# A change to a kernel

A Trainium2 kernel in raw Bass. Each change is traced through the code before it is run; then its result is given, and at the end why.

## The inputs

From the reference program:

~~~python
kernel_name = 'mk_xattn_seq_d2_seqx_r4_f9a3ee'
~~~

The reference program's inputs, by name, type and shape:

~~~text
x: float32 [128, 128, 256]
ctx_1024: float32 [128, 128, 256]
mask_1x1xSxS2_fk1: float32 [1, 1, 128, 128]
mask_Bx1x1xS2_fk0: float32 [128, 1, 1, 128]
L0_xattn_mask: float32 [256, 256]
L0_xattn_wq: float32 [128, 16, 3]
L0_xattn_wk: float32 [128, 16, 3]
L0_xattn_wv: float32 [128, 16, 3]
L0_xattn_gamma: float32 [128]
L0_xattn_beta: float32 [128]
L1_xattn_mha1_wq: float32 [256, 256]
L1_xattn_mha1_bq: float32 [256]
L1_xattn_mha1_wk: float32 [256, 256]
L1_xattn_mha1_bk: float32 [256]
L1_xattn_mha1_wv: float32 [256, 256]
L1_xattn_mha1_bv: float32 [256]
L1_xattn_mha1_wo: float32 [256, 256]
L1_xattn_mha1_bo: float32 [256]
L1_xattn_mha2_wq: float32 [256, 256]
L1_xattn_mha2_bq: float32 [256]
L1_xattn_mha2_wk: float32 [256, 256]
L1_xattn_mha2_bk: float32 [256]
L1_xattn_mha2_wv: float32 [256, 256]
L1_xattn_mha2_bv: float32 [256]
L1_xattn_mha2_wo: float32 [256, 256]
L1_xattn_mha2_bo: float32 [256]
L1_xattn_ffn_w1: float32 [256, 1024]
L1_xattn_ffn_b1: float32 [1024]
L1_xattn_ffn_w2: float32 [1024, 256]
L1_xattn_ffn_b2: float32 [256]
L1_xattn_ln1_g: float32 [256]
L1_xattn_ln1_b: float32 [256]
L1_xattn_ln2_g: float32 [256]
L1_xattn_ln2_b: float32 [256]
L1_xattn_ln3_g: float32 [256]
L1_xattn_ln3_b: float32 [256]
~~~

## The kernel

This version passes the check below. Parts that the changes do not touch are left out, as marked.

~~~python
import itertools
from contextlib import ExitStack
import concourse.bass as bass
from concourse import mybir
F32 = mybir.dt.float32
BF16 = mybir.dt.bfloat16
F32R = mybir.dt.float32r
ALU = mybir.AluOpType
ACT = mybir.ActivationFunctionType
P = 128
D = 16
TILES = 4
TOK = TILES * P
CHUNKS = 16
HI, MID, LO = range(3)
SLOTS = [(HI, HI), (HI, MID), (HI, LO), (MID, HI), (MID, MID), (LO, HI)]
STACK = len(SLOTS) * D
# ... lines 18 to 20 left out
PLANS = (
    dict(
# ... lines 23 to 28 left out
        pool_steps={'add': (7, 1), 'power': (8, 1)},
# ... lines 30 to 41 left out
    dict(
# ... lines 43 to 45 left out
        dve_steps={'recip': (6, 2), 'merge': (6, 2), 'add': (8, 2), 'stats': (9, 0), 'moments': (9, 1)},
# ... lines 47 to 64 left out
    dict(
# ... lines 66 to 68 left out
        dve_steps={'recip': (5, 1), 'merge': (5, 2), 'low': (7, 1), 'add': (8, 1), 'stats': (8, 1), 'moments': (9, 0), 'epsilon': (9, 1)},
# ... lines 70 to 89 left out
        self.k, self.par = k, par
# ... lines 91 to 96 left out
def wait(eng, sem, value):
    if isinstance(value, int) and value <= 0:
        return
    eng.wait_ge(sem, value)
def iterations(nc, eng, n, before, after, body):
    for t in range(-before, n + after):
        body(Unit(t // 2, t % 2))
def play(nc, eng, n, before, program, started, ahead, overlap, ahead_starts, lag):
# ... lines 105 to 118 left out
    iterations(nc, eng, n, before, 1, body)
# ... lines 120 to 156 left out
def upper(values):
    return values.bitcast(BF16)[:, 1::2]
def constants(nc, top, mid, l0, io, c):
    def sb(name, shape, dt=F32):
        c[name] = top.enter_context(nc.sbuf_tensor(name, shape, dt))
        return c[name]
# ... lines 163 to 168 left out
    L = io["x"].shape[2]
# ... lines 170 to 174 left out
    rows = {n: sb(n, [P, L]) for n in ("ln2_g", "ln2_b")}
# ... lines 176 to 186 left out
    rows.update({n: sb_mid(n, [P, L]) for n in ("ln1_g", "ln1_b", "mha1_bo")})
# ... lines 188 to 196 left out
    rows.update({n: sb_l0(n, [P, L]) for n in ("mha2_bo", "ffn_b2")})
    conv = {n: sb_l0(f"conv_{n}", [P, 3, P]) for n in "qkv"}
# ... lines 199 to 221 left out
    late_loads += [(t[:, :], io[n].partition_broadcast(P)) for n, t in rows.items()]
# ... lines 223 to 254 left out
    def expand_taps(dve, n):
        i = "qkv".index(n)
        if i == 0:
            dve.wait_ge(pool_setup, IDENT)
            nc.vector.tensor_reduce(group_of[:, :], ident[:, :].rearrange("p (g o) -> p g o", o=D),
                                    op=ALU.add, axis=mybir.AxisListType.X).then_inc(expanded, 1)
            dve.wait_ge(expanded, 1)
            dve.wait_ge(taps_in, 16 * 3)
        for tap in range(3):
            out = conv[n][:, tap, :].rearrange("p (g o) -> p g o" if n == "v" else "p (o g) -> p g o", o=D)
            nc.vector.tensor_tensor(out, taps[n][:, tap, :].unsqueeze(1).to_broadcast([P, P // D, D]),
                                    group_of[:, :].unsqueeze(2).to_broadcast([P, P // D, D]), ALU.mult
                                    ).then_inc(expanded, 1)
    def prepare_masks(dve):
# ... lines 269 to 275 left out
        nc.vector.tensor_tensor(mask0t_parts[:, 1, :, :], mask0t[:, :, :], mask0t_parts[:, 0, :, :], ALU.subtract
                                ).then_inc(masks_ready, 1)
    def prepare_late(dve):
# ... lines 279 to 286 left out
        nc.vector.tensor_copy(pad_parts[:, 0, :], upper(pad[:, :])).then_inc(late_done, 1)
        nc.vector.tensor_tensor(pad_rest[:, :], pad[:, :], upper(pad[:, :]), ALU.subtract).then_inc(late_done, 1)
# ... lines 289 to 293 left out
        nc.vector.tensor_copy(pad_parts[:, 1, :], upper(pad_rest[:, :])).then_inc(late_done, 1)
        nc.vector.tensor_tensor(pad_parts[:, 2, :], pad_rest[:, :], upper(pad_rest[:, :]), ALU.subtract
# ... lines 296 to 302 left out
                                      start=(kt == 0), stop=(kt == 1))
        mm.then_inc(bvwo, 1)
    def add_bias(dve, bank):
        nc.vector.tensor_tensor(rows["ln2_b"][:, :], rows["ln2_b"][:, :], rows["ffn_b2"][:, :], ALU.add)
        nc.vector.tensor_tensor(rows["ln1_b"][:, :], rows["ln1_b"][:, :], rows["mha2_bo"][:, :], ALU.add
                                ).then_inc(late_done, 1)
        dve.wait_ge(bvwo, 1)
        dve.wait_ge(late_done, 11)
        for i, n in enumerate(("mha1_bo", "ln1_b")):
            nc.vector.tensor_tensor(rows[n][:, :], rows[n][:, :], bank[:, i * L:(i + 1) * L], ALU.add)
    c["setup"] = dict(load_taps=load_taps, load_masks=load_masks, load_late=load_late, store_pad=store_pad,
                      make_ident=make_ident, expand_taps=expand_taps, prepare_masks=prepare_masks,
                      prepare_late=prepare_late, turn_bias=turn_bias, add_bias=add_bias)
def attention(nc, top, scope, c, io, phase):
    conv = phase == 0
    name = ("l0", "mha1", "mha2")[phase]
    H = 8 if conv else 16
    QUADS = H // 4
    KT = 2 if conv else 1
    BU = TILES // KT
    N = io["x"].shape[0] // BU
    GROUPS = H // 8
    HALVES = 2 * GROUPS
    VSTEPS = 2
    W = P if conv else 2 * P
    SCALE = 8.0 ** -0.5 if conv else float(D) ** -0.5
    EPS = 1e-5 if conv else 1e-6
    L = io["x"].shape[2]
    KEYS = KT * P
    SH = 512 // KEYS
    SCORED = STACK + (3 if phase == 2 else 0)
# ... lines 334 to 339 stand in the diff
    def sb(n, shape, dt=F32):
        if n not in shared:
            shared[n] = scope.enter_context(nc.sbuf_tensor(f"{'l0' if conv else 'mha'}_{n}", shape, dt))
        return shared[n]
    signals = c["signals"][phase % 2]
    stage0, stage1 = c["signals"]
    def sem(n):
        if n not in signals:
            signals[n] = top.enter_context(nc.semaphore(f"{('even', 'odd')[phase % 2]}_{n}"))
        return signals[n]
    if conv:
        x_pad = sb("x_pad", [P, 2, BU, L + 2])
        c_pad = sb("c_pad", [P, 2, BU, L + 2])
        x_parts = [sb(f"{n}_parts", [P, 2, 2, BU, L + 2], F32R) for n in ("x", "c")]
    else:
        xin = sb("xin", [P, 2, 2, TOK])
        x_rounded = sb("x_rounded", [P, 2, 2, TOK], F32R)
    if phase == 2:
        cin = own("cin", [P, 2, TOK])
        c_odd = own("c_odd", [P, 2, 2, TOK], F32R)
    if phase == 1:
        weights, w_parts = [], c["mha1_parts"]
    else:
        weights = [c["conv"][n][:, :, :] for n in "qk"] if conv else c["weights"]["mha2"]
        kept = [] if conv else c["mha1_parts"]
        w_parts = kept + [own(f"w{n}_parts", [P, 2, weights[n].shape[1], weights[n].shape[2]], F32R)
                          for n in range(len(kept), len(weights))]
    INPUTS = 1 if phase == 1 else 2
    KV = INPUTS - 1
    def raw(n, par):
        if conv:
            return (x_pad, c_pad)[n][:, par, :, :]
        return cin[:, :, :] if n else xin[:, par if phase == 1 else 0, :, :]
    def x_part(n, par, part):
        if conv:
            return x_parts[n][:, par, part, :, :]
        if n and par:
            return c_odd[:, part, :, :]
        half = n if phase == 2 else par
        return xin[:, half, :, :].bitcast(F32R) if part else x_rounded[:, half, :, :]
    yproj = sb("yproj", [P, 2, TOK])
    parts = [sb("parts0", [P, HALVES, 3, TOK], BF16)]
    resid = stack = vals = junk = units_row = max_parts = max_rows = probs = heads_out = recips = None
    merged = merged_t_parts = merged_t = z = stats = moments = rstd = shift = y = y_t = None
    def allocate():
        nonlocal resid, stack, vals, junk, units_row, max_parts, max_rows, probs, heads_out, recips
        nonlocal merged, merged_t_parts, merged_t, z, stats, moments, rstd, shift, y, y_t
        parts.append(sb("parts1", [P, HALVES, 3, TOK], BF16))
        resid = sb("resid", [P, 2, TILES * W])
        stack = sb("stack", [P, 2, 2 * H, TOK], BF16)
        vals = sb("vals", [P, 2, TILES, H, D + 1])
        if phase != 2:
            junk = sb("junk", [P, 2, 512], BF16)
        units_row = own("units_row", [3, 2 if phase == 2 else 1, TOK if conv else P], BF16)
        max_parts = sb("max_parts", [P, TILES, 3, H])
        max_rows = sb("max_rows", [3 * H, 2 * P], BF16)
        probs = sb("probs", [P, RING, 512])
        heads_out = sb("heads_out", [P, 2, QUADS * P])
        recips = sb("recips", [P, H])
        merged = sb("merged", [P, 2, H * D])
        if phase == 2:
            merged_t_parts = sb("merged_t_parts", [P, 2, 2, P], F32R)
        else:
            merged_t = sb("merged_t", [P, 2, P])
        z = sb("z", [P, 2, W])
        stats = sb("stats", [P, 2, 6])
        moments = sb("moments", [P, 2, 2])
        rstd = sb("rstd", [P, 2, 1])
        shift = sb("shift", [P, 2, 1])
        y = sb("y", [P, 2, TILES, W])[:, :, :, :] if conv else resid[:, :, :].rearrange("p a (b d) -> p a b d", b=TILES)
        y_t = sb("y_t", [P, 2 if conv else 1, TILES * W])
    if phase != 1:
        allocate()
    bank = c["banks"]
    work, sbank, tbank, pvbank, fbank = bank[0:2], bank[2:4], bank[4:6], bank[6], bank[7]
    if phase == 1:
        work, sbank = sbank, work
    const_ready, row_ready = sem("const_ready"), sem("row_ready")
    ones_in = [sem(f"ones_in{i}") for i in range(2)]
    xin_ld = [sem(f"xin_ld{i}") for i in range(2)]
    resid_ld = [sem(f"resid_ld{i}") for i in range(2)]
    padded = sem("padded")
    resid_ready = sem("resid_ready")
    w_hi, w_lo = sem("w_hi"), sem("w_lo")
    x_hi, x_lo, c_lo = sem("x_hi"), sem("x_lo"), sem("c_lo")
    work_mm, work_out = sem("work_mm"), sem("work_out")
    mid_done = sem("mid_done")
    rest_step, split_done = sem("rest_step"), sem("split_done")
    stack_in = [[sem(f"stack_in{p}{half}") for half in range(2)] for p in range(2)]
    score_mm, score_max = sem("score_mm"), sem("score_max")
    max_step, max_split = sem("max_step"), sem("max_split")
    max_in = [sem(f"max_in{i}") for i in range(2)]
# ... lines 432 to 456 left out
    mask2_units = io["mask2_parts"].rearrange("t (u b) m -> u t (b m)", b=TILES) if phase == 2 else None
    XIN_LOADS = INPUTS
    STORES = 2
    HALF_SIDE = [(g, side) for side in range(2) for g in range(GROUPS)]
# ... lines 461 to 465 left out
    def place(side, h):
        return 2 * h + side if conv else H * side + 2 * (h % 8) + h // 8
    def side_of(sides):
        if len(sides) == 2:
            return slice(0, 2 * H)
        return slice(sides[0], 2 * H, 2) if conv else slice(H * sides[0], H * sides[0] + H)
# ... lines 472 to 474 left out
    SCO = [(j, h) for j in range(TILES) for h in range(0, H, SH)]
# ... lines 476 to 485 left out
    P_SLOT = [slots[-1] for slots, what, _, _ in plan["work"] if what == "project"]
    def scores_in(t, slot):
        return [(t.plus(off), i) for off in (0, 1) for i in range(CHUNKS)
                if SCORE_SLOT[i] == slot + 16 * (1 - off) and exists(t.plus(off), N)]
    def products_in(t, slot):
        u, i = (t, slot - PV_LAG) if slot >= PV_LAG else (t.plus(-1), slot - PV_LAG + CHUNKS)
        return [(u, i // 4)] if i % 4 == 3 and exists(u, N) else []
    def splits_in(t, slot):
        return [(t.plus(off), half) for off in (0, 1) for half in range(2)
                if SCORE_SLOT[8 * half + 7] + plan["split_lag"] == slot + 16 * (1 - off)
                and exists(t.plus(off), N)]
    def finish_in(t, slot, step):
        return [(t.plus(off), j) for off in (0, -1) for j in range(TILES)
                if 4 * j + plan["steps"][step] == slot - 16 * off and exists(t.plus(off), N)]
    def vector_in(t, slot, pos, steps="dve_steps"):
        return [(t.plus(off), j, step) for off in (0, -1) for j in range(TILES) for step, at in plan[steps].items()
                if (4 * j + at[0], at[1]) == (slot - 16 * off, pos)
                and exists(t.plus(off), N)]
    def bank_of(t, what, step):
        if phase == 1 and what == "turn_y" and t.number() == N:
            return tbank[step % 2]
        return work[banks.bank(what, step)]
    def work_count(u, what, step):
        return banks.number(u, what, step) + 1
    def turned(u, j, back=0):
        v, i = u.plus((j - back) // TILES), (j - back) % TILES
        return work_count(v, "turn_y", i) if exists(v, N) else 0
    def projected(u, i):
        return HALVES * u.u + i + 1
    def fill_side(eng, u, half, side):
        tokens = slice(2 * half * P, 2 * (half + 1) * P)
        if side == 0:
            wait(eng, att_mm, CHUNKS * (u.u - 2) + 8 * (half + 1) if u.number() not in (0, 1) else 0)
            if phase == 2:
                eng.dma_start(stack[STACK:SCORED, u.par, side_of((1,)), tokens],
                             mask2_units[u.u][:, tokens].unsqueeze(1).to_broadcast([3, H, 2 * P])
                             ).then_inc(stack_in[u.par][half], 16)
        wait(eng, split_done, projected(u, GROUPS * (side + 1) - 1))
        for s, part, sides in FILLS:
            if sides[-1] == side:
                eng.dma_start(stack[s:STACK:len(SLOTS), u.par, side_of(sides), tokens],
                             parts[u.par][:, GROUPS * sides[0]:GROUPS * (sides[-1] + 1), part, tokens]
                             ).then_inc(stack_in[u.par][half], 16)
    def sync_program(sp):
        def load(u, n):
            if phase == 2:
                if u.number() in (0, 1):
                    sp.wait_ge(stage1["work_mm"], c["stage1_values"])
                if u.number() in (0, 1, 2):
                    sp.wait_ge(stage1[f"stored{u.par}"], 16 * STORES * (u.k + 1))
                if n == 1:
                    wait(sp, c_lo, u.u)
                elif exists(u.plus(-1), N):
                    wait(sp, work_mm, work_count(u.plus(-1), "project", GROUPS - 1))
            if phase == 1 and u.number() in (0, 1):
                for p in range(2):
                    sp.wait_ge(stage0[f"stored{p}"], c["stage0_stored"] * (u.u + 1))
            if phase != 2 and n == 0 and exists(u.plus(-2), N):
                wait(sp, work_mm, work_count(u.plus(-2), "values", VSTEPS - 1))
            if conv:
                sp.dma_start((x_pad, c_pad)[n][:, u.par, :, 1:L + 1], (x_units, c_units)[n][u.u]).then_inc(xin_ld[u.par], 16)
            else:
                sp.dma_start(by_row(raw(n, u.par)), (xt_units, ct_units)[n][u.u]).then_inc(xin_ld[u.par], 16)
        def fill_ones(*halves):
            sp.wait_ge(row_ready, 2 if phase == 2 else 1)
            for p in halves:
                if phase == 2:
                    sp.wait_ge(stage1["att_mm"], CHUNKS * (N - 1 + p))
                for n, rows, side in ((0, slice(SCORED, STACKED), 1), (1, slice(STACK, SCORED), 0))[0:2 if phase == 2 else 1]:
                    to = stack[rows, p, side_of((side,)), :]
                    if not conv:
                        to = to.rearrange("r h (b t) -> r (h b) t", t=P)
                    sp.dma_start(to, units_row[:, n, :].unsqueeze(1).to_broadcast(to.shape)).then_inc(ones_in[p], 16)
        def load_resid(u):
            if conv:
                wait(sp, z_done, TILES * (u.u - 1))
            else:
                wait(sp, stored[u.par], 16 * STORES * u.k)
# ... lines 564 to 567 left out
        def fill_stack(u, half):
            fill_side(sp, u, half, 0)
            fill_side(sp, u, half, 1)
        def store(u):
            wait(sp, y_done, TILES * (u.u + 1))
# ... lines 573 to 576 left out
            wait(sp, work_out, turned(u, TILES - 1))
# ... lines 578 to 585 left out
        def slots(t):
# ... lines 587 to 611 left out
            if conv and t.number() == -2:
                for half in range(2):
                    fill_side(sp, t.plus(2), half, 0)
# ... lines 615 to 621 left out
            if phase != 1 and t.number() == -2:
                for side in range(2) if phase == 2 else (1,):
                    for half in range(2):
                        fill_side(sp, t.plus(2), half, side)
# ... lines 626 to 634 left out
    def tensor_program(pe):
# ... lines 636 to 678 left out
                if conv:
                    for tap in range(3):
                        at = j * P + tap
                        mm = nc.tensor.matmul(bank_[:, j * P:(j + 1) * P], c_pad[:, u.par, i, at:at + P],
                                              c["conv"]["v"][:, tap, :], start=(tap == 0), stop=(tap == 2))
                else:
                    for kt in range(2):
                        for a, b in PRODUCTS:
                            mm = nc.tensor.matmul(bank_[:, j * L:(j + 1) * L], block_of(x_part(KV, u.par, b), kt)[:, 2 * i + j, :],
                                                  w_parts[2][:, a, kt, :], start=(kt, a, b) == (0, 0, 0),
                                                  stop=(kt, a, b) == (1, *PRODUCTS[-1]))
            if piece == pieces - 1:
                mm.then_inc(work_mm, 1)
        def score_step(u, i):
            j, h0 = SCO[i]
            if i % 8 == 0:
                pe.wait_ge(stack_in[u.par][i // 8], 16 * FILLED * (u.k + 1))
            if i == 0 and phase == 2 and u.number() in (0, 1):
                pe.wait_ge(ones_in[u.par], ONES)
            if i == 0 and phase == 2 and u.number() == 0:
                pe.wait_ge(stage1["work_out"], c["stage1_before_last"])
            wait(pe, score_max, CHUNKS * u.u + i - 1)
            first = (j // KT) * KT * P
            for s in range(SH):
                h = h0 + s
                mm = nc.tensor.matmul(sbank[i % 2][:, s * KEYS:(s + 1) * KEYS],
                                      stack[0:SCORED, u.par, place(0, h), j * P:(j + 1) * P],
                                      stack[0:SCORED, u.par, place(1, h), first:first + KEYS], start=True, stop=True)
            mm.then_inc(score_mm, 1)
        def max_turn(u, half, bank_):
            pe.wait_ge(max_split, 2 * u.u + half + 1)
            for j in range(2):
                mm = nc.tensor.transpose(bank_[0:3 * H, j * 64:(j + 1) * 64].bitcast(BF16),
                                         upper(max_parts[:, 2 * half + j, :, :].rearrange("p a h -> p (a h)")),
                                         c["identb"][:, :])
            mm.then_inc(work_mm, 1)
# ... lines 715 to 721 stand in the diff
            key = ((j // KT) * KT + kt) * P
            masked = i in plan["pe_masks"]
            if masked:
                if u.number() == 0:
                    pe.wait_ge(c["masks_ready"], c["masks_parted"])
                for part in range(2):
                    mask = c["mask0t_parts"][:, part, kt, (j % 2) * P:(j % 2 + 1) * P]
                    nc.tensor.matmul(tbank[i % 2][:, :].rearrange("p (s l) -> p s l", s=4), c["ident_r"][:, :],
                                     mask.unsqueeze(1).to_broadcast([P, 4, P]), start=part == 0, stop=False)
            for s in range(4):
                h = 4 * q + s
                mm = nc.tensor.matmul(tbank[i % 2][:, s * P:(s + 1) * P],
                                      stack[0:STACKED, u.par, place(1, h), key:key + P],
                                      stack[0:STACKED, u.par, place(0, h), j * P:(j + 1) * P],
                                      start=not masked, stop=not masked or s == 3)
            mm.then_inc(att_mm, 1)
        def pv_tile(u, j):
            if j == 0:
                pe.wait_ge(work_out, work_count(u, "values", VSTEPS - 1))
            wait(pe, heads_done, TILES * u.u + j)
            pe.wait_ge(att_exp, CHUNKS * u.u + 4 * j + 4)
            for i in range(4 * j, 4 * j + 4):
                _, q, kt = ATT[i]
                for s in range(4):
                    mm = nc.tensor.matmul(pvbank[32 * s:32 * s + D + 1, q * P:(q + 1) * P],
                                          vals[:, u.par, (j // KT) * KT + kt, 4 * q + s, :],
                                          probs[:, i % RING, s * P:(s + 1) * P], start=(kt == 0),
                                          stop=(kt == KT - 1), tile_position=(0, 32 * s))
            mm.then_inc(att_pv, 1)
        def turn_heads(u, j):
            n = TILES * u.u + j
            pe.wait_ge(heads_done, n + 1)
            wait(pe, merged_done if conv else z_done, n)
# ... lines 755 to 783 left out
        def slots(t):
            for slot in range(16):
# ... lines 786 to 791 left out
                for u, what, step, piece, pieces in banks.in_slot(t, slot):
                    bank_ = bank_of(t, what, step)
                    if piece == 0:
                        wait(pe, work_out, banks.free(u, what, step))
# ... lines 796 to 809 left out
                    for at in finish_in(t, slot, "turn_merged"):
                        turn_merged(*at)
                for at in finish_in(t, slot, "turn"):
                    turn_heads(*at)
                if conv and t.number() == N and slot == 8:
                    pe.wait_ge(att_exp, CHUNKS * N)
                    c["setup"]["turn_bias"](pe, tbank[0])
                yield
        return start, slots
    def scalar_program(act):
        def project_out(u, i, bank_):
            g, side = HALF_SIDE[i]
            wait(act, split_done, projected(u, i) - 2)
            if i == 0 and phase == 2 and u.number() in (0, 1):
                act.wait_ge(stage1["split_done"], HALVES * N)
                for half in range(2):
                    act.wait_ge(stage1[f"stack_in{u.par}{half}"], c["stage1_fills"] * N // 2)
            if i == 0:
                for half in range(2):
                    wait(act, stack_in[u.par][half], 16 * FILLED * u.k)
            args = {"scale": SCALE if side == 0 else 1.0}
            if not conv:
                args["bias"] = ((c["bq"], c["bk"])[side])[name][:, g:g + 1]
            for out in (yproj[:, i % 2, :], parts[u.par][:, i, HI, :]):
                last = nc.scalar.activation(out, bank_[:, :], ACT.Identity, **args)
            last.then_inc(work_out, 1)
        def value_out(u, i, bank_):
            if i == 0:
                wait(act, att_pv, TILES * (u.u - 1))
            nc.scalar.activation(vals[:, u.par, 2 * i:2 * i + 2, :, 0:D],
                                 bank_[:, 0:2 * H * D].rearrange("p (j h d) -> p j h d", j=2, d=D), ACT.Copy
# ... lines 841 to 853 stand in the diff
            if i not in DVE_MASKS:
                act.wait_ge(att_mm, CHUNKS * u.u + i + 1)
            else:
                act.wait_ge(att_masked, len(DVE_MASKS) * u.u + DVE_MASKS.index(i) + 1)
            nc.scalar.activation(probs[:, i % RING, :], tbank[i % 2][:, :], ACT.Exp).then_inc(att_exp, 1)
        def heads_copy(u, j):
            act.wait_ge(att_pv, TILES * u.u + j + 1)
            wait(act, turn_mm, TILES * u.u + j - 1)
            nc.scalar.activation(heads_out[:, j % 2, :], pvbank[:, 0:QUADS * P], ACT.Copy
                                 ).then_inc(heads_done, 1)
        def merged_out(u, j):
            act.wait_ge(mt_mm, TILES * u.u + j + 1)
            to = merged_t_parts[:, 0, :, :] if phase == 2 else merged_t[:, :, :]
            nc.scalar.activation(to, fbank[:, 0:2 * P].rearrange("p (a s) -> p a s", a=2), ACT.Copy
                                 ).then_inc(mt_out, 1)
        def y_out(u, j, bank_):
            if j == 0 and conv:
                wait(act, stored[u.par], 16 * STORES * u.k)
            elif j == 0 and exists(u.plus(-1), N):
                act.wait_ge(stored[u.plus(-1).par], 16 * STORES * (u.plus(-1).k + 1))
            if conv and j == 0 and u.number() == 0:
                act.wait_ge(c["l0_rows_in"], 16 * c["l0_rows_loads"])
            for a in range(W // P):
                last = nc.scalar.activation(y_t[:, u.par if conv else 0, j * W + a * P:j * W + (a + 1) * P],
                                            bank_[:, a * P:(a + 1) * P], ACT.Identity,
                                            scale=ln_gc[:, a:a + 1], bias=ln_bc[:, a:a + 1])
            last.then_inc(work_out, 1)
        def round_x(u):
            if conv:
                act.wait_ge(padded, u.u + 1)
            else:
                act.wait_ge(xin_ld[u.par], 16 * XIN_LOADS * (u.k + 1))
            readers = [(u.plus(-1), "project", GROUPS - 1)] if phase == 2 and exists(u.plus(-1), N) else []
# ... lines 887 to 945 left out
    def vector_program(dve):
        def start():
            if phase != 2:
                nc.vector.memset(pvbank[:, :], 0.0).then_inc(max_step, 1)
# ... lines 950 to 953 left out
            if conv:
                c["setup"]["expand_taps"](dve, "q")
                c["setup"]["expand_taps"](dve, "k")
            if phase != 2:
                for n in range(len(weights)):
                    weight_low(n)
            if conv:
                c["setup"]["expand_taps"](dve, "v")
                c["setup"]["prepare_masks"](dve)
        def weight_low(n):
            dve.wait_ge(w_hi, n + 1)
            nc.vector.tensor_tensor(w_parts[n][:, 1, :, :], weights[n], w_parts[n][:, 0, :, :], ALU.subtract
                                    ).then_inc(w_lo, 1)
        def rest_of_c(u):
            dve.wait_ge(x_hi, u.u + 1)
            nc.vector.tensor_tensor(x_part(1, u.par, 1), raw(1, u.par), x_part(1, u.par, 0), ALU.subtract
                                    ).then_inc(c_lo, 1)
        def merged_low(u, j):
            dve.wait_ge(mt_out, TILES * u.u + j + 1)
            nc.vector.tensor_tensor(merged_t_parts[:, 1, :, :], fbank[:, 0:2 * P].rearrange("p (a s) -> p a s", a=2),
                                    merged_t_parts[:, 0, :, :], ALU.subtract).then_inc(mt_low, 1)
        def max_of(u, i, piece):
            j, h0 = SCO[i]
            if conv and u.number() == 0 and i == 0 and piece == 0:
                dve.wait_ge(c["masks_ready"], c["masks_scaled"])
            if piece == 0:
                if i % 8 == 0 and exists(u.plus(-1), N):
                    dve.wait_ge(work_mm, work_count(u.plus(-1), "max", i // 8))
                wait(dve, score_max, CHUNKS * u.u + i - 1)
                dve.wait_ge(score_mm, CHUNKS * u.u + i + 1)
            if phase == 2:
                if piece == 0:
                    col = (h0 % 8) * GROUPS + h0 // 8
                    nc.vector.tensor_reduce(max_parts[:, j, 0, col:col + SH * GROUPS - 1:GROUPS],
                                            sbank[i % 2][:, :].rearrange("p (s k) -> p s k", s=SH), op=ALU.max,
                                            axis=mybir.AxisListType.X).then_inc(score_max, 1)
                return
            mask = c["mask0"][:, j % 2, :] if conv else c["mask1"][:, :]
            for s in range(piece * SH // 2, (piece + 1) * SH // 2):
                cols = slice(s * KEYS, (s + 1) * KEYS)
                h = h0 + s
                col = (h % 8) * GROUPS + h // 8
                ins = nc.vector.tensor_tensor_reduce(
                    out=junk[:, i % 2, cols], in0=sbank[i % 2][:, cols], in1=mask, scale=1.0, scalar=LOWEST,
                    op0=ALU.add, op1=ALU.max, accum_out=max_parts[:, j, 0, col:col + 1])
            if piece == 1:
                ins.then_inc(score_max, 1)
        def mask_scores(u, i):
            j, q, kt = ATT[i]
            dve.wait_ge(att_mm, CHUNKS * u.u + i + 1)
            if conv:
                l0 = (j % 2) * P
                mask = c["mask0t"][:, kt, l0:l0 + P]
            else:
                mask = c["mask1t"][:, :]
            bank_ = tbank[i % 2][:, :].rearrange("p (s l) -> p s l", s=4)
            nc.vector.tensor_tensor(bank_, bank_, mask.unsqueeze(1).to_broadcast([P, 4, P]), ALU.add
                                    ).then_inc(att_masked, 1)
        def split_first(u, i):
            rest = yproj[:, i % 2, :]
            hi, mid, lo = (parts[u.par][:, i, part, :] for part in range(3))
            dve.wait_ge(work_out, work_count(u, "project", i))
            nc.vector.tensor_tensor(rest, rest, hi, ALU.subtract).then_inc(rest_step, 1)
            dve.wait_ge(rest_step, i + 1)
            nc.vector.tensor_copy(mid, rest).then_inc(mid_done, 1)
            dve.wait_ge(mid_done, i + 1)
            nc.vector.tensor_tensor(lo, rest, mid, ALU.subtract).then_inc(split_done, 1)
        def mid_part(u, i):
            dve.wait_ge(rest_step, HALVES * u.u + i + 1)
            nc.vector.tensor_copy(parts[u.par][:, i, MID, :], yproj[:, i % 2, :]).then_inc(mid_done, 1)
        def normalise(u, j):
            r = j % 2
            dve.wait_ge(rstd_done, TILES * u.u + j + 1)
            nc.vector.tensor_scalar(z[:, r, :], z[:, r, :], moments[:, r, 0:1], rstd[:, r, 0:1],
                                    ALU.subtract, ALU.mult).then_inc(normed, 1)
        def recip(u, j):
            heads = fbank[:, 0:QUADS * P].rearrange("p (h e) -> p h e", e=32)
            dve.wait_ge(turn_mm, TILES * u.u + j + 1)
            nc.vector.reciprocal(recips[:, :].unsqueeze(2), heads[:, :, D:D + 1]).then_inc(recip_done, 1)
        def merge(u, j):
            n = TILES * u.u + j
            heads = fbank[:, 0:QUADS * P].rearrange("p (h e) -> p h e", e=32)
            if conv:
                wait(dve, z_done, n - 1)
            dve.wait_ge(recip_done, n + 1)
            nc.vector.tensor_tensor(merged[:, j % 2, :].rearrange("p (h d) -> p h d", d=D), heads[:, :, 0:D],
                                    recips[:, :].unsqueeze(2).to_broadcast([P, H, D]), ALU.mult
                                    ).then_inc(merged_done, 1)
        def add(u, j):
            n = TILES * u.u + j
            wait(dve, work_mm, turned(u, j, 2))
            wait(dve, scaled, n - 1)
# ... lines 1046 to 1050 left out
            nc.vector.tensor_tensor(z[:, j % 2, :], fbank[:, 0:W], resid[:, u.par, j * W:(j + 1) * W],
                                    ALU.add).then_inc(z_done, 1)
# ... lines 1053 to 1058 left out
        def epsilon(u, j):
            dve.wait_ge(moments_done, TILES * u.u + j + 1)
            var = moments[:, j % 2, 1:2]
            nc.vector.tensor_scalar(var, var, EPS, None, ALU.add).then_inc(var_done, 1)
        STEP = {"recip": recip, "merge": merge, "add": add, "stats": stats_of, "moments": moments_of,
                "epsilon": epsilon, "low": merged_low}
        def slots(t):
# ... lines 1066 to 1094 left out
            if conv and t.number() == -1:
                for n, parts_ in enumerate(c["mha1_parts"]):
                    dve.wait_ge(c["next_w_hi"], n + 1)
                    nc.vector.tensor_tensor(parts_[:, 1, :, :], c["weights"]["mha1"][n], parts_[:, 0, :, :],
                                            ALU.subtract).then_inc(c["next_w_lo"], 1)
        return start, slots
    def gpsimd_program(pool):
        def pad_edges(u):
            pool.wait_ge(xin_ld[u.par], 16 * XIN_LOADS * (u.k + 1))
            for buf in (x_pad, c_pad):
                ins = nc.gpsimd.tensor_copy(buf[:, u.par, :, 0:L + 2:L + 1], buf[:, u.par, :, 2:L:L - 3])
            ins.then_inc(padded, 1)
        def rest_of_x(u):
            pool.wait_ge(x_hi, u.u + 1)
            for n in range(2 if conv else 1):
                ins = nc.gpsimd.tensor_tensor(x_part(n, u.par, 1), raw(n, u.par), x_part(n, u.par, 0), ALU.subtract)
            ins.then_inc(x_lo, 1)
        def add_bias(u):
            pool.wait_ge(resid_ld[u.par], 16 * (u.k + 1))
            r = resid[:, u.par, :].rearrange("p (b d) -> p b d", b=TILES)
            nc.gpsimd.tensor_tensor(r, r, bo[:, :].unsqueeze(1).to_broadcast([P, TILES, L]), ALU.add
                                    ).then_inc(resid_ready, 1)
        def first_rest(u, i):
            if u.number() == 1 and i == 0:
                pool.wait_ge(split_done, HALVES)
            pool.wait_ge(work_out, work_count(u, "project", i))
            rest = yproj[:, i % 2, :]
            nc.gpsimd.tensor_tensor(rest, rest, parts[u.par][:, i, HI, :], ALU.subtract).then_inc(rest_step, 1)
        def low_part(u, i):
            n = HALVES * u.u + i
            rest = yproj[:, i % 2, :]
            pool.wait_ge(mid_done, n + 1)
            nc.gpsimd.tensor_tensor(parts[u.par][:, i, LO, :], rest, parts[u.par][:, i, MID, :], ALU.subtract
                                    ).then_inc(split_done, 1)
        def split_max(u, half):
            m, rest, lo = (max_parts[:, 2 * half:2 * half + 2, part, :] for part in range(3))
            pool.wait_ge(score_max, CHUNKS * u.u + 8 * half + 8)
            nc.gpsimd.tensor_tensor(rest, m, m.bitcast(BF16)[:, :, 1::2], ALU.subtract).then_inc(max_step, 1)
            pool.wait_ge(max_step, 2 * u.u + half + (1 if phase == 2 else 2))
            nc.gpsimd.tensor_tensor(lo, rest, rest.bitcast(BF16)[:, :, 1::2], ALU.subtract).then_inc(max_split, 1)
        def add(u, j):
            n = TILES * u.u + j
            if j == 0:
                pool.wait_ge(resid_ld[u.par], 16 * (u.k + 1))
            wait(pool, work_mm, turned(u, j, 2))
            pool.wait_ge(merged_done, n + 1)
            nc.gpsimd.tensor_tensor(z[:, j % 2, :], merged[:, j % 2, :], resid[:, u.par, j * W:(j + 1) * W],
                                    ALU.add).then_inc(z_done, 1)
        def power(u, j):
            n = TILES * u.u + j
            mean, var = moments[:, j % 2, 0:1], moments[:, j % 2, 1:2]
            r = rstd[:, j % 2, :]
            if conv and u.number() == 0 and j == 0:
                pool.wait_ge(c["pool_setup"], c["power_ready"])
            if phase != 2:
                pool.wait_ge(moments_done, n + 1)
                nc.gpsimd.tensor_tensor(var, var, c["epsilons"][:, phase:phase + 1], ALU.add).then_inc(var_done, 1)
            pool.wait_ge(var_done, n + 1)
            nc.gpsimd.tensor_tensor(r, var, c["minus_half"][:, :], ALU.pow).then_inc(rstd_done, 1)
            if phase != 2:
                pool.wait_ge(rstd_done, 2 * n + 1)
                nc.gpsimd.tensor_scalar(shift[:, j % 2, :], mean, r, -1.0, ALU.mult, ALU.mult).then_inc(rstd_done, 1)
        def affine(u, j):
            n = TILES * u.u + j
            row = y[:, u.par, j, :]
            if conv and j == 0:
                wait(pool, stored[u.par], 16 * STORES * u.k)
                if u.number() == 0:
                    pool.wait_ge(c["l0_rows_in"], 16 * c["l0_rows_loads"])
            pool.wait_ge(normed, n + 1)
            nc.gpsimd.tensor_tensor(row, z[:, j % 2, :], ln_g[:, 0:W], ALU.mult).then_inc(scaled, 1)
            pool.wait_ge(scaled, n + 1)
            nc.gpsimd.tensor_tensor(row, row, ln_b[:, 0:W], ALU.add).then_inc(y_done, 1)
        def start():
            if conv:
                c["setup"]["make_ident"](pool)
        def slots(t):
# ... lines 1172 to 1175 left out
            for slot in range(16):
# ... lines 1177 to 1180 left out
                for pos in range(3):
                    for u, j, step in vector_in(t, slot, pos, "pool_steps"):
                        (add if step == "add" else power)(u, j)
# ... lines 1184 to 1203 left out
def run(nc, stage, before=3, started=False, ahead=None, overlap=0, ahead_starts=False, lag=0):
    n = stage["n"]
    def programs(kind, eng):
        return (stage[kind](eng), started, ahead[kind](eng) if ahead else None, overlap, ahead_starts,
# ... lines 1208 to 1226 left out
def feed_forward(nc, top, c, io):
    NB, _, L = io["x"].shape
# ... lines 1229 to 1232 left out
    W1_PIECES = (slice(0, 2 * P), slice(2 * P, F))
    with ExitStack() as ctx:
        def sb(n, shape, dt=F32):
            return ctx.enter_context(nc.sbuf_tensor(f"ffn_{n}", shape, dt))
# ... lines 1237 to 1243 left out
        rows = {n: sb(n, [P, L]) for n in ("ln3_g", "ln3_b")}
# ... lines 1245 to 1268 left out
        def _(sp):
# ... lines 1270 to 1273 left out
            def body(t):
# ... lines 1275 to 1277 left out
                if exists(u, N):
                    wait(sp, x_lo, u.u - 1)
# ... lines 1280 to 1282 left out
                if t.number() == -2:
                    for n, row in rows.items():
# ... lines 1285 to 1288 left out
                if exists(u, N):
                    wait(sp, y_done, TILES * (u.u + 1))
                    sp.dma_start(out_units[u.u], y[:, u.par, :, :]).then_inc(stored[u.par], 16)
                if exists(t, N):
                    wait(sp, z_done, TILES * (t.u - 1))
# ... lines 1294 to 1298 left out
        def _(pe):
            def hidden_tile(u, f):
# ... lines 1301 to 1304 left out
                wait(pe, h_split, FT * u.u + f - 3)
# ... lines 1306 to 1331 left out
        def _(act):
            def split_x(u):
                wait(act, h_mm, FT * (u.u - 1))
# ... lines 1335 to 1340 left out
            def body(t):
# ... lines 1342 to 1348 left out
                wait(act, o_mm, TILES * (t.u - 1))
                for f in range(FT):
                    n = FT * t.u + f
                    wait(act, h_split, n - 1)
# ... lines 1353 to 1361 left out
        def _(dve):
            def split_x(u):
                dve.wait_ge(x_hi, u.u + 1)
                nc.vector.tensor_tensor(x_parts[:, u.par, 1, :, :], xin[:, u.par, :, :], x_parts[:, u.par, 0, :, :],
                                        ALU.subtract).then_inc(x_lo, 1)
            def split_hidden(u, f):
                dve.wait_ge(h_out, FT * u.u + f + 1)
                nc.vector.tensor_tensor(hidden_parts[:, u.par, 1, f, :], hidden[:, f % 2, :],
                                        hidden_parts[:, u.par, 0, f, :], ALU.subtract).then_inc(h_split, 1)
            def add(u, j):
# ... lines 1372 to 1374 left out
                wait(dve, scaled, n - 1)
                dve.wait_ge(o_mm, n + 1)
                nc.vector.tensor_tensor(z[:, j % 2, :], obank[j][:, 0:L], resid[:, u.par, j, :], ALU.add
                                        ).then_inc(z_done, 1)
            def moments_of(u, j):
# ... lines 1380 to 1386 left out
                nc.vector.tensor_scalar(moments[:, r, 1:2], moments[:, r, 1:2], EPS, None, ALU.add
                                        ).then_inc(var_done, 1)
            def normalise(u, j):
                r = j % 2
                dve.wait_ge(rstd_done, TILES * u.u + j + 1)
                nc.vector.tensor_scalar(z[:, r, :], z[:, r, :], moments[:, r, 0:1], rstd[:, r, 0:1],
                                        ALU.subtract, ALU.mult).then_inc(normed, 1)
            def rest_of_piece(i):
                at = W1_PIECES[i]
                dve.wait_ge(weights_hi, i + 1)
                nc.vector.tensor_tensor(w1_parts[:, 1, :, at], w1[:, :, at], w1_parts[:, 0, :, at], ALU.subtract
                                        ).then_inc(weights_lo, 1)
            def body(t):
# ... lines 1400 to 1404 left out
                for f in range(FT):
# ... lines 1406 to 1410 left out
                    if exists(u, N) and f % 2 == 0:
                        add(u, j)
# ... lines 1413 to 1415 left out
                if t.number() == 0:
                    dve.wait_ge(weights_hi, 3)
                    nc.vector.tensor_tensor(w2_parts[:, 1, :, :], w2[:, :, :], w2_parts[:, 0, :, :], ALU.subtract
# ... lines 1419 to 1421 left out
        def _(pool):
            def body(t):
                for j in range(TILES):
# ... lines 1425 to 1430 left out
                    if j == 0:
                        wait(pool, stored[t.par], 16 * t.k)
                    pool.wait_ge(normed, n + 1)
                    nc.gpsimd.tensor_tensor(row, z[:, r, :], rows["ln3_g"][:, :], ALU.mult).then_inc(scaled, 1)
                    pool.wait_ge(scaled, n + 1)
                    nc.gpsimd.tensor_tensor(row, row, rows["ln3_b"][:, :], ALU.add).then_inc(y_done, 1)
# ... lines 1437 to 1479 left out
def kernel(**inputs):
# ... lines 1481 to 1484 left out
    for name, a in _laid_out(inputs).items():
        arrays[f"in_{name}"] = a
        io[name] = nc.dram_tensor(f"in_{name}", a.shape, mybir.dt.from_np(a.dtype), kind="ExternalInput").ap()
    NB, S, L = arrays["in_x"].shape
    io["mask2_parts"] = nc.dram_tensor("mask2_parts", (3, NB, S), mybir.dt.bfloat16, kind="Internal").ap()
    for name in ("x1", "o1", "o2"):
        io[name] = nc.dram_tensor(f"rows_{name}", (NB // TILES, S, TILES, L), F32, kind="Internal").ap()
        io[f"{name}t"] = nc.dram_tensor(f"cols_{name}", (NB // TILES, P, TILES, 2, S), F32, kind="Internal").ap()
    io["out"] = nc.dram_tensor("out_0", (NB, S, L), F32, kind="ExternalOutput").ap()
# ... lines 1494 to 1496 left out
~~~

## The check

Each version is built for the chip and then run in the instruction-level simulator with its race detector on. The run must end, and the outputs must be finite and agree with the reference within bounds. A version can fail by a data race, a semaphore race, a deadlock, NaN or inf, wrong values, a read of memory that it has not written, or a refusal by the build. The simulator fills memory that was never written with NaN and refuses most reads of bytes that still belong to an earlier tile. The race detector takes semaphore waits and drains, with what follows from them, as order. Queue order serves between TensorE's matmuls and transposes, except in the row-tile case below; on another engine it does not order a compute instruction's write after an earlier compute instruction's read, whatever the distance. It also counts as data races, when nothing orders them, two engines on one PSUM bank and 32-partition quadrant, reads included; two matmuls from different row tiles of one tiling mode into one bank and quadrant; and two Pool instructions in which different Q7 cores both read or both write the same 16 partitions, the cores being counted from each operand's start partition. A wait on an engine's compute instruction covers its earlier compute instructions. Most reads of SBUF or PSUM bytes last written under another tensor's name are refused, padding included.

## Change 1, to the kernel above

~~~diff
--- before.py
+++ after.py
@@ -334,6 +334,7 @@
     STACKED = SCORED + 3
     ONES = (2 if phase == 2 else 1) * 16
     RING = 8
+    MAX_SENDS = 1 if conv else 3
     def own(n, shape, dt=F32):
         return scope.enter_context(nc.sbuf_tensor(f"{name}_{n}", shape, dt))
     shared = c["shared"] if not conv else {}
@@ -715,7 +716,7 @@
         def attend_step(u, i):
             j, q, kt = ATT[i]
             if i % 8 == 0:
-                pe.wait_ge(max_in[i // 8], 16 * (u.u + 1))
+                pe.wait_ge(max_in[i // 8], 16 * MAX_SENDS * (u.u + 1))
                 if u.number() in (0, 1) and i == 0:
                     pe.wait_ge(ones_in[u.par], ONES)
             wait(pe, att_exp, CHUNKS * u.u + i - 1)
@@ -841,13 +842,16 @@
                                  ).then_inc(work_out, 1)
         def max_rows_out(u, half, bank_):
             if half == 1:
-                act.wait_ge(max_in[0], 16 * (u.u + 1))
+                act.wait_ge(max_in[0], 16 * MAX_SENDS * (u.u + 1))
             else:
-                wait(act, max_in[1], 16 * u.u)
+                wait(act, max_in[1], 16 * MAX_SENDS * u.u)
             nc.scalar.activation(max_rows[:, :], bank_[0:3 * H, 0:P].bitcast(BF16), ACT.Copy).then_inc(work_out, 1)
             act.wait_ge(work_out, work_count(u, "max", half))
-            act.dma_start(stack[SCORED:STACKED, u.par, side_of((0,)), 2 * half * P:2 * (half + 1) * P], max_rows[:, :]
-                          ).then_inc(max_in[half], 16)
+            tokens = slice(2 * half * P, 2 * (half + 1) * P)
+            for part in range(MAX_SENDS):
+                act.dma_start(stack[SCORED + 3 * part // MAX_SENDS:SCORED + 3 * (part + 1) // MAX_SENDS, u.par, side_of((0,)), tokens],
+                              max_rows[3 * H * part // MAX_SENDS:3 * H * (part + 1) // MAX_SENDS, :]
+                              ).then_inc(max_in[half], 16)
         def exp_step(u, i):
             if i % 4 == 0:
                 wait(act, att_pv, TILES * u.u + i // 4 - 1)
~~~

### Trace

1. The hunks, in order.
   - Hunk 1: a new name `MAX_SENDS`, which is 1 for `conv` (phase 0) and 3 for phases 1 and 2.
   - Hunk 2: `attend_step` on TensorE waits for `max_in[i // 8]` at `16 * MAX_SENDS * (u.u + 1)`.
   - Hunk 3: both `max_in` waits of `max_rows_out` on ScalarE are scaled. The one DMA from `max_rows` to `stack[SCORED:STACKED, ...]` becomes a loop of `MAX_SENDS` DMAs, each adding 16 to `max_in[half]`.

2. Scope of `MAX_SENDS`. It is assigned in `attention` after `conv`, and `tensor_program` and `scalar_program` are nested functions of the same call, so each phase sees its own value. Phase 0 gets 1, phases 1 and 2 get 3. `tokens` is a plain local of `max_rows_out`.

3. Slices for phase 0 (H = 8, SCORED = 96, STACKED = 99). The loop runs once with part 0. Destination rows are `96 + 0 // 1` to `96 + 3 // 1`, hence 96:99. Source rows are `0` to `24 // 1`, all 24. The token slice is the former one, so phase 0 issues the same DMA with the same counts.

4. Slices for phase 1 (H = 16, SCORED = 96). `3 * part // MAX_SENDS` binds as `(3 * part) // 3 = part`. Destinations are rows 96:97, 97:98 and 98:99. Sources `48 * part // 3` give 0:16, 16:32 and 32:48. Phase 2 has SCORED = 99, so destinations are 99, 100 and 101, with STACKED = 102. The three pieces cover all 48 source rows and all three destination rows once, with no overlap.

5. Do the values land where the single DMA put them? The transpose writes rows from `rearrange("p a h -> p (a h)")`, so row `a * 16 + h` holds part a of column h. The old copy paired the flat source (48, 256) with the destination (3, 16, 256), so row a took source rows 16a to 16a+15. Piece a now takes exactly those rows. Side 0 is `slice(0, 16)`, since `H * 0` to `H * 0 + 16`. The mapping is identical.

6. Is the new operand legal? The destination is (1, 16, 256) in one partition: dim 0 is the partition with count 1, dim 1 steps 512 elements within the partition's row, and dim 2 is contiguous. The source is 16 partitions of 256 bf16, 512 bytes each. The Trainium skill's SBUF page warns against reaching other partitions through a later dim; here the later dim of the destination stays inside `stack`'s own row, up to index (u.par, 15, 511). Rank inequality between the sides, (1, 16, 256) against (16, 256), has the same form as the unchanged phase 0 pair (3, 8, 256) against (24, 256), where the element count also agrees. The DMA is plain, bf16 to bf16, issued from ScalarE. Each has few descriptors, so the 65,535 limit is far away.

7. Counts, phase 1, first unit u = 0. Half 0: `wait(act, max_in[1], 0)` returns at once. The activation writes `max_rows`, ScalarE waits for `work_out`, and then issues three DMAs on `max_in[0]`. The total becomes 48. Half 1: ScalarE waits for `max_in[0] >= 48`, which needs all three to have landed, and only then overwrites `max_rows`. It then sends three on `max_in[1]`, reaching 48.
   - u = 1, half 0: wait `max_in[1] >= 48`, then `max_in[0]` climbs from 48 to 96. Half 1 waits for 96.
   - u = N - 1: half 0 waits for `max_in[1] >= 48 (N - 1)`, half 1 waits for `max_in[0] >= 48 N`. The last totals are 48 N each.
   - TensorE at i = 0 and i = 8 waits for `48 * (u + 1)`, a value that is reached each time.

8. Question: with three DMAs in flight on one semaphore, can a wait pass before one of them has landed? The DMA page of the Trainium skill warns that an intermediate threshold can be filled by a later DMA's early engines. Here no wait uses 16 or 32 above a base: every threshold is a full multiple of 48. A later group could only spoil this by starting early. Group u+1 of `max_in[0]` is issued after `act.wait_ge(max_in[0], 16 * MAX_SENDS * (u.u + 1))` in half 1 of u, so group u is fully in by then. Group u+1 of `max_in[1]` is issued after half 0 of u+1 waited for `max_in[1]` at `48 * (u + 1)`. Hence the value 48(u+1) is met only by groups 0 to u, and the suspicion falls.

9. Question: do the three DMAs of one group conflict? Their source rows are only read, and their destinations are three different partitions. No order between them is needed. The activation writing `max_rows` precedes them by the `work_out` wait at `work_count(u, "max", half)`, which stands before the loop and so covers all three.

10. Write after read on `stack` rows SCORED:STACKED. Unit u overwrites the buffer that u - 2 attended. The ScalarE exponentials of u - 2 wait for `att_mm` (or for `att_masked`, itself behind `att_mm` on VectorE) at every chunk. All three DMAs come at the place in the ScalarE stream where the single one stood, so what precedes them is unchanged. The exact slot order is in left-out lines. Scores read `stack[0:SCORED]`, which excludes these rows.

11. Phase hand-over. Phases 1 and 2 share `max_rows` and `stack`, and phases 0 and 2 share `max_in` through `c["signals"][phase % 2]`. Phase 2 counts from `u.u = 0`, in `max_in` as in `stack_in`, which requires the even semaphores to start again at zero; those lines are left out. The different factor in phase 0 (16) and phase 2 (48) then does not mix. The last phase 1 sends are covered by TensorE's wait for `48 * N` before chunk 8 of the last unit, and from there by `att_mm` into ScalarE's exponentials. No printed line reads `stage1["max_in..."]` with an old constant.

12. Deadlock question: does any waiter depend on the DMAs being issued in between? ScalarE issues the three without a wait between them, and the waiters ask only for sums that the loop supplies. No new edge enters the cycle of engines. Space is untouched, since no tensor is added.

13. Weighing. No fault was found in the slices, the counts or the order. The riskiest new access is TensorE's read of rows SCORED:STACKED after three independent DMAs on one semaphore; `pe.wait_ge(max_in[i // 8], 16 * MAX_SENDS * (u.u + 1))` with full multiples of 48 closes it. What remains open is only a left-out use of `max_in` or a builder objection to the single-partition destination, neither of which the printed lines suggest. The forecast is that the version passes.

Verdict before the run: it passes the check (chance of passing: 91 in 100).

### Result

The version passed the check. It also gave the right result on a Trainium2 chip.

## Why change 1 passed

A near version was refused by the build:

~~~text
AssertionError: Cannot rearrange SBTensorHandle or PSumTensorHandle across different partitions
  line 103, in iterations: body(Unit(t // 2, t % 2))
  line 117, in body: for _ in slots(t):
  line 934, in slots: {"project": project_out, "values": value_out, "max": max_rows_out, "turn_y": y_out}[what](u, step, bank_)
  line 850, in max_rows_out: act.dma_start(rows.rearrange("r h t -> h r t"), max_rows[:, :]).then_inc(max_in[half], 16)
~~~

From that version to this one (the hunks that bear on the fault; 3 others are left out):

~~~diff
--- before.py
+++ after.py
@@ -335,4 +335,5 @@
     ONES = (2 if phase == 2 else 1) * 16
     RING = 8
+    MAX_SENDS = 1 if conv else 3
     def own(n, shape, dt=F32):
         return scope.enter_context(nc.sbuf_tensor(f"{name}_{n}", shape, dt))
@@ -392,5 +393,5 @@
             junk = sb("junk", [P, 2, 512], BF16)
         units_row = own("units_row", [3, 2 if phase == 2 else 1, TOK if conv else P], BF16)
-        max_parts = sb("max_parts", [P, TILES, H, 3])
+        max_parts = sb("max_parts", [P, TILES, 3, H])
         max_rows = sb("max_rows", [3 * H, 2 * P], BF16)
         probs = sb("probs", [P, RING, 512])
@@ -518,6 +519,6 @@
             wait(eng, att_mm, CHUNKS * (u.u - 2) + 8 * (half + 1) if u.number() not in (0, 1) else 0)
             if phase == 2:
-                eng.dma_start(stack[STACK:SCORED, u.par, side_of((1,)), tokens].rearrange("r h t -> h r t"),
-                             mask2_units[u.u][:, tokens].unsqueeze(0).to_broadcast([H, 3, 2 * P])
+                eng.dma_start(stack[STACK:SCORED, u.par, side_of((1,)), tokens],
+                             mask2_units[u.u][:, tokens].unsqueeze(1).to_broadcast([3, H, 2 * P])
                              ).then_inc(stack_in[u.par][half], 16)
         wait(eng, split_done, projected(u, GROUPS * (side + 1) - 1))
@@ -710,5 +711,5 @@
             for j in range(2):
                 mm = nc.tensor.transpose(bank_[0:3 * H, j * 64:(j + 1) * 64].bitcast(BF16),
-                                         upper(max_parts[:, 2 * half + j, :, :].rearrange("p h a -> p (h a)")),
+                                         upper(max_parts[:, 2 * half + j, :, :].rearrange("p a h -> p (a h)")),
                                          c["identb"][:, :])
             mm.then_inc(work_mm, 1)
@@ -716,5 +717,5 @@
             j, q, kt = ATT[i]
             if i % 8 == 0:
-                pe.wait_ge(max_in[i // 8], 16 * (u.u + 1))
+                pe.wait_ge(max_in[i // 8], 16 * MAX_SENDS * (u.u + 1))
                 if u.number() in (0, 1) and i == 0:
                     pe.wait_ge(ones_in[u.par], ONES)
@@ -842,11 +843,14 @@
         def max_rows_out(u, half, bank_):
             if half == 1:
-                act.wait_ge(max_in[0], 16 * (u.u + 1))
+                act.wait_ge(max_in[0], 16 * MAX_SENDS * (u.u + 1))
             else:
-                wait(act, max_in[1], 16 * u.u)
+                wait(act, max_in[1], 16 * MAX_SENDS * u.u)
             nc.scalar.activation(max_rows[:, :], bank_[0:3 * H, 0:P].bitcast(BF16), ACT.Copy).then_inc(work_out, 1)
             act.wait_ge(work_out, work_count(u, "max", half))
-            rows = stack[SCORED:STACKED, u.par, side_of((0,)), 2 * half * P:2 * (half + 1) * P]
-            act.dma_start(rows.rearrange("r h t -> h r t"), max_rows[:, :]).then_inc(max_in[half], 16)
+            tokens = slice(2 * half * P, 2 * (half + 1) * P)
+            for part in range(MAX_SENDS):
+                act.dma_start(stack[SCORED + 3 * part // MAX_SENDS:SCORED + 3 * (part + 1) // MAX_SENDS, u.par, side_of((0,)), tokens],
+                              max_rows[3 * H * part // MAX_SENDS:3 * H * (part + 1) // MAX_SENDS, :]
+                              ).then_inc(max_in[half], 16)
         def exp_step(u, i):
             if i % 4 == 0:
~~~

The easiest place to break was the count. In phases 1 and 2 three DMAs now add 16 each to `max_in[half]`. Every printed reader uses `16 * MAX_SENDS`, so TensorE passes only at 48(u+1). ScalarE waits for the full earlier total before it rewrites `max_rows`, so a later group cannot fill the count. The Trainium skill's DMA page supplies that rule: only the full increment means that the data has landed.

The second place is the row order. `"p a h -> p (a h)"` puts part a in source rows 16a to 16a+15, so each piece goes to one `stack` row in plain order.

The near version kept the parts innermost, `"p h a -> p (h a)"`, and had to reorder the destination: `rows.rearrange("r h t -> h r t")`. That moves the partition dim r behind h, and the message refuses it: "Cannot rearrange SBTensorHandle or PSumTensorHandle across different partitions". The builder's rule comes from the message. The SBUF and DMA pages agree that partitions come from dim 0 alone. Making `max_parts` part-major keeps r first. The phase 2 mask fill in `fill_side` had the same rearrange and lost it too; no run shows it refused by itself.

The trace in hindsight. The forecast was right. Steps 5, 7 and 8 decided it: the (a h) row order, then 48 per group with every wait on a full total. Recounted: 6·16 = 96 for `SCORED` in phases 0 and 1, 99 in phase 2; 3·16 = 48 source rows; three increments of 16 make 48.

Step 13 left open whether the builder takes the single-partition destination; the pass, and the right result on the chip, settle that for this case. Step 10's slot order and step 11's start of the shared even semaphores rest on left-out lines. The simulator's pass shows no race there, though not which line prevents it.

To carry over. When one DMA into SBUF is split into several on one semaphore, check that every wait on it uses the new full total and that each piece's flat order matches its source. Keep the SBUF side's partition dim first; reorder the data's layout instead.
